# A change to a kernel

A Trainium2 kernel in raw Bass. Each change is traced through the code before it is run; then its result is given, and at the end why.

## The inputs

From the reference program:

~~~python
kernel_name = 'mk_conv_attn_hybrid_d2_conv_nhwc256_r2_672dbb'
~~~

The reference program's inputs, by name, type and shape:

~~~text
x: float32 [4, 32, 32, 128]
L0_conv_v_w: float32 [128, 256]
L0_conv_v_b: float32 [256]
L0_conv_qd_w: float32 [128, 144]
L0_conv_qd_b: float32 [144]
L0_conv_qs_w: float32 [128, 72]
L0_conv_qw_w: float32 [128, 72]
L0_conv_qw_b: float32 [72]
L0_conv_out_w: float32 [256, 128]
L0_conv_out_b: float32 [128]
L0_conv_prior: float32 [1, 1, 1, 1, 9, 2]
L0_conv_dscale: float32 [1, 1, 1, 8, 1, 1]
L1_attn_W_x: float32 [256, 128]
L1_attn_b_x: float32 [256]
L1_attn_W_slice: float32 [32, 32]
L1_attn_b_slice: float32 [32]
L1_attn_W_temp: float32 [1, 32]
L1_attn_b_temp: float32 [1]
L1_attn_W_out: float32 [128, 256]
L1_attn_b_out: float32 [128]
L1_ffn_Wr: float32 [128, 8]
L1_ffn_br: float32 [8]
L1_ffn_ln_g: float32 [8, 128]
L1_ffn_ln_b: float32 [8, 128]
L1_ffn_W1: float32 [8, 128, 512]
L1_ffn_b1: float32 [8, 512]
L1_ffn_W2: float32 [8, 512, 128]
L1_ffn_b2: float32 [8, 128]
~~~

## The kernel

This version passes the check below. Parts that the changes do not touch are left out, as marked.

~~~python
from contextlib import ExitStack
from collections import namedtuple
import concourse.bass as bass
from concourse import mybir
F32 = mybir.dt.float32
I32 = mybir.dt.int32
U32 = mybir.dt.uint32
ALU = mybir.AluOpType
ACT = mybir.ActivationFunctionType
AX = mybir.AxisListType.X
P = 128
B, HH, WW, C = 4, 32, 32, 128
N = HH * WW
NT = N // P
# ... lines 15 to 19 left out
HALF_ROWS = 64
# ... lines 21 to 39 left out
HG, S, DH = 4, 32, 32
LOG_NEG_LOG_EPS = 2.625792
EPS = 1e-5
E, HID = 8, 512
HJ = HID // P
EJ = E * HJ
TOP = 2
# ... lines 47 to 111 left out
xn_ready xt_turned xt_copied router_summed router_chain exp_ready gate_chain gate_done gate_turned
gateT_copied b2_summed b2_added
sort_consts rows_zeroed own_chain ranks_summed rank_chain slots_ready tiles_ready columns_ready rows_sorted
# ... lines 115 to 144 left out
    at = slot - first
    return range(count * at // slots, count * (at + 1) // slots) if 0 <= at < slots else range(0)
def conv_attn_moe(nc, t_in, out):
    x_d = t_in["x"].rearrange("b h w c -> (b h w) c").rearrange("(b t p) c -> b p t c", t=NT, p=P)
    out_d = out.rearrange("b h w c -> (b h w) c").rearrange("(b t p) c -> b p t c", t=NT, p=P)
    with ExitStack() as ctx:
        def sb(name, shape, dt=F32):
            return ctx.enter_context(nc.sbuf_tensor(name, shape, dt))
# ... lines 153 to 158 left out
        sorted_dram = nc.dram_tensor("sorted_rows", [ROWS * P, C], F32, kind="Internal").ap()
        expert_dram = nc.dram_tensor("expert_rows", [ROWS * P, C], F32, kind="Internal").ap()
        values_dram = nc.dram_tensor("group_values", [B, G, N, GC], F32, kind="Internal").ap()
        ident = sb("ident", [P, P])
# ... lines 163 to 165 left out
        wq = sb("wq", [C, COLS])
        wv = sb("wv", [C, G * GC])
# ... lines 168 to 171 left out
        outw = sb("outw", [P, G, C])
        outb_b = sb("outb_b", [P, C])
        boutb_b = sb("boutb_b", [P, C])
# ... lines 175 to 179 left out
        wxT = sb("wxT", [C, 256])
        woutT = sb("woutT", [P, 2, C])
        wt_col = sb("wt_col", [P, 1])
        wc = sb("wc", [C, 2 * P])
        wtc = sb("wtc", [C, 2 * DH])
        wr = sb("wr", [C, E])
        br_b = sb("br_b", [P, E])
        lngT = sb("lngT", [C, E])
# ... lines 188 to 194 stand in the diff
        pos = sb("pos", [P, 2, SET_TILES * K])
        row_i = sb("row_i", [P, 2], I32)
        row_f = sb("row_f", [P, 1])
        pick = sb("pick", [P, NV])
# ... lines 199 to 202 left out
        ones = sb("ones", [P, P])
        earlier = sb("earlier", [P, P])
        before_e = sb("before_e", [P, E, E])
        full_tiles = sb("full_tiles", [P, E])
        x_tok = sb("x_tok", [P, TILES, C])
# ... lines 208 to 215 left out
        at = [0]
        def part(n):
            at[0] += n
            assert at[0] <= REGION, at[0]
            return region[:, at[0] - n:at[0]]
        xwide = part(N + 8)
        xnorm = xwide[:, 0:N]
        xdiff = part(N)
        v_flat = part(NT * G * GC)
        v_sb = v_flat.rearrange("p (t m) -> p t m", t=NT)
        q_flat = part(4 * QN)[0:SETS, :]
        q_all = q_flat.rearrange("p (q g i a k) -> p q g i a k", q=4, g=G, i=NI, a=NA)
        turn_flat = part(G * KINDS * P)
# ... lines 229 to 231 left out
        row_diff = ring_flat[:, G * KINDS * SETS:G * KINDS * SETS + N]
# ... lines 233 to 248 left out
        at[0] = 0
        tn_tok = part(NT * C).rearrange("p (t c) -> p t c", t=NT)
        tnT = part(N)
# ... lines 252 to 255 left out
        woven_slices = slices(part(512), part(512), part(2 * N), part(NT * 256), *(part(2 * P) for _ in range(4)))
        x_flat = xsb[:, :, :, :, :].rearrange("p d s v x -> p (d s v x)")
        y_flat = ysb[:, :, :, :, :].rearrange("p d s u y -> p (d s u y)")
        last_slices = slices(y_flat[:, 0:512], y_flat[:, 512:1024], x_flat[:, 0:2 * N], x_flat[:, 2 * N:4 * N],
                             *(y_flat[:, 1024 + 2 * P * i:1024 + 2 * P * (i + 1)] for i in range(4)))
# ... lines 261 to 267 stand in the diff
        row_marks = part(TOP * NT * E).rearrange("p (c t e) -> p c t e", c=TOP, e=E)
        tile_marks = part(E * E).rearrange("p (i e) -> p i e", e=E)
        owner = part(ROWS * E).rearrange("p (i e) -> p i e", e=E)
        owner_col = part(ROWS * HJ * E).rearrange("p (i j e) -> p i j e", j=HJ, e=E)
        assert at[0] <= REGION - ROWS * C - ROWS * P - 2 * HID
        at[0] = REGION - ROWS * C - ROWS * P - 2 * HID
        xsT = part(ROWS * P).rearrange("p (i n) -> p i n", i=ROWS)
        hT = part(2 * HID).rearrange("p (r j n) -> p r j n", r=2, j=HJ)
        rows_in = region[:, REGION - ROWS * C:REGION].rearrange("p (i c) -> p i c", i=ROWS)
        assert at[0] <= REGION - ROWS * C
        last_rows = x_flat[:, 0:ROWS * C].rearrange("p (i c) -> p i c", i=ROWS)
        last_xsT = x_flat[:, ROWS * C:ROWS * (C + P)].rearrange("p (i n) -> p i n", i=ROWS)
# ... lines 280 to 307 left out
        a_norm = sb("a_norm", [P, 2])
        a_rn = sb("a_rn", [P, 2])
        a_sc = sb("a_sc", [P, 2])
        gate = sb("gate", [P, NT, E])
# ... lines 312 to 317 stand in the diff
        row_no = sb("row_no", [P, 2, TOP * NT], U32)
        reached = sb("reached", [P, ROWS, E + 1])
        owner_f = sb("owner_f", [P, ROWS])
        owner_no = sb("owner_no", [P, 2, ROWS], I32)
# ... lines 322 to 324 left out
        g_w = sb("g_w", [P, 2, TOP, NT])
# ... lines 326 to 330 left out
        g_e = sb("g_e", [P, NT])
        g_den = sb("g_den", [P, NT])
        ps = ctx.enter_context(nc.psum_tensor("ps", [P, 8, 512], F32))
# ... lines 334 to 339 left out
        def pcol(bank, t):
            return ps[:, bank + t // 4, (t % 4) * P:(t % 4 + 1) * P]
# ... lines 342 to 345 left out
        def bank_of(b, use):
            return 6 if b < B - 1 else (4, 2, 0)[use % 3]
# ... lines 348 to 351 left out
        def ring_of(b, i):
            r = i % RING
            return r, b * len(range(r, ROWS, RING)) + i // RING + 1
        def ring_part(b, i, w):
# ... lines 356 to 361 stand in the diff
            return 6 if b else 6 - 2 * h
        def project_bank(ig):
            return 6 if ig < IMAGES_GROUPS - 1 else 4
        def rows_of(ig):
# ... lines 366 to 386 left out
        def _(sp):
            def load(dst, src, which="rest"):
                loads[which] += 1
                sp.dma_start(dst, src).then_inc(s.weights_loaded if which == "rest" else s.conv_weights_loaded, 16)
            def bc(ap, n, rows=P):
                return ap.rearrange("(o n) -> o n", o=1).broadcast_to([rows, n])
            def load_conv_weights():
                nk = G * K
                load(wd_raw, t_in["L0_conv_qd_w"], "conv")
                load(wq[:, 2 * nk:3 * nk], t_in["L0_conv_qs_w"], "conv")
                load(wq[:, 3 * nk:4 * nk], t_in["L0_conv_qw_w"], "conv")
                load(wv[:, :], t_in["L0_conv_v_w"], "conv")
                load(bd_raw, bc(t_in["L0_conv_qd_b"], 2 * nk), "conv")
                load(prior_b[:, :, :].rearrange("p k d -> p (k d)"),
                     bc(t_in["L0_conv_prior"].rearrange("a b c d k x -> (a b c d k x)"), 2 * K), "conv")
                load(dscale_b[:, :], bc(t_in["L0_conv_dscale"].rearrange("a b c g k x -> (a b c g k x)"), G), "conv")
                load(qbias[:, 3 * nk:4 * nk], bc(t_in["L0_conv_qw_b"], nk), "conv")
                load(outb_b[:, :], bc(t_in["L0_conv_out_b"], C), "conv")
                for j in range(4):
                    load(outw[j * GC:(j + 1) * GC, :, :],
                         t_in["L0_conv_out_w"].rearrange("(g c) o -> c g o", g=G), "conv")
                sp.wait_ge(s.constants_made, EARLY_CLEAR)
                load(vbias[0:1, :], bc(t_in["L0_conv_v_b"], G * GC, 1), "conv")
            def load_other_weights():
                load(wx_raw, t_in["L1_attn_W_x"].rearrange("(h p) c -> p h c", p=P))
                load(wout_raw, t_in["L1_attn_W_out"])
                for h in range(HG):
                    load(ws_raw[h * S:(h + 1) * S, :].rearrange("p (j d) -> p j d", j=HG),
                         t_in["L1_attn_W_slice"].rearrange("g (o d) -> g o d", o=1).broadcast_to([S, HG, DH]))
                load(lng, t_in["L1_ffn_ln_g"])
                load(lnb, t_in["L1_ffn_ln_b"])
                load(b1_raw, t_in["L1_ffn_b1"].rearrange("e (j p) -> (e j) p", p=P))
                load(boutb_b[:, :], bc(t_in["L1_attn_b_out"], C))
                load(bx_b[:, :], bc(t_in["L1_attn_b_x"], 256))
                with nc.allow_non_contiguous_dma(reason="bias columns of a few hundred numbers"):
                    load(bx_col[:, :], t_in["L1_attn_b_x"].rearrange("(h p) -> p h", p=P))
                    for h in range(HG):
                        load(bslice_raw[h * S:(h + 1) * S, :], t_in["L1_attn_b_slice"].rearrange("(p o) -> p o", o=1))
                        load(wt_col[h * S:(h + 1) * S, :], t_in["L1_attn_W_temp"].rearrange("o p -> p o"))
# ... lines 426 to 432 stand in the diff
                  .then_inc(s.rows_zeroed, 16)
            def store_values(b):
                sp.wait_ge(s.columns_biased, COLUMN_STEPS * b + 1)
                sp.wait_ge(s.values_copied, (NT - 1) * (b + 1))
# ... lines 437 to 465 left out
            def load_weights(b, i):
# ... lines 467 to 474 left out
                sp.dma_start(ring_part(b, i, 0), t_in["L1_ffn_W1"][bass.ds(e, 1), :, :].rearrange("e d h -> d (e h)"))\
                  .then_inc(ring_loaded[r], 16)
                sp.dma_start(ring_part(b, i, 1).rearrange("p (j d) -> p j d", j=HJ),
                             t_in["L1_ffn_W2"][bass.ds(e, 1), :, :].rearrange("e (j p) d -> p (e j) d", p=P))\
                  .then_inc(ring_loaded[r], 16)
            def load_experts():
                sp.wait_ge(s.out_summed, IMAGES_GROUPS)
                for e in range(E):
                    sp.dma_start(resident[:, e, 0, :], t_in["L1_ffn_W1"][e]).then_inc(s.experts_resident, 16)
                    sp.dma_start(resident[:, e, 1, :].rearrange("p (j d) -> p j d", j=HJ),
                                 t_in["L1_ffn_W2"][e].rearrange("(j p) d -> p j d", p=P))\
# ... lines 486 to 544 left out
        def _(pl):
            pl.memset(ident[:, :], 0.0).then_inc(s.constants_made, 1)
            pl.memset(gn_avg[:, :], 1.0 / GN_GROUP).then_inc(s.constants_made, 1)
            pl.wait_ge(s.constants_made, 2)
            pl.affine_select(out=ident[:, :], in_=ident[:, :], compare_op=ALU.not_equal, fill=1.0, base=0,
# ... lines 550 to 569 left out
            for u in range(NU):
                other = slice((1 - u) * NV * K, (2 - u) * NV * K)
                pl.memset(turn_in[:, :, 2 + u, :, other], 0.0).then_inc(s.constants_made, 1)
            pl.memset(xwide[:, N:N + 8], 0.0).then_inc(s.constants_made, 1)
# ... lines 574 to 579 left out
                    pl.wait_ge(s.constants_made, 18 + q)
                v = head_pick[:, :].rearrange("p (j g) -> p j g", g=S)
                pl.affine_select(out=v, in_=v, compare_op=ALU.not_equal, fill=1.0, base=-32 * q,
                                 pattern=[[-S // HG, HG], [0, S]], channel_multiplier=1).then_inc(s.constants_made, 1)
# ... lines 584 to 589 stand in the diff
            pl.affine_select(out=earlier[:, :], in_=earlier[:, :], compare_op=ALU.is_gt, fill=0.0, base=0,
                             pattern=[[1, P]], channel_multiplier=-1).then_inc(s.sort_consts, 1)
            def sort_rows(b, m):
                c, t = m // NT, m % NT
# ... lines 594 to 617 left out
            def y_distances(ch):
# ... lines 619 to 623 left out
                pl.tensor_tensor(ysb[:, ch % DEPTH, 0:sets, NU - 1, :],
                                 rows_of(ig)[:, 1, first:first + sets].rearrange("p (s o) -> p s o", o=1)
                                 .broadcast_to([P, sets, GRID]),
                                 count[:, :].rearrange("p (o q) -> p o q", o=1).broadcast_to([P, sets, GRID]),
                                 ALU.subtract).then_inc(s.y_away, 1)
            def weigh(ch):
                ig, first, sets = chunk_of(ch)
                pl.wait_ge(s.y_within, ch + 1)
                for u in range(NU):
                    pl.tensor_tensor(ysb[:, ch % DEPTH, 0:sets, u, :], ysb[:, ch % DEPTH, 0:sets, NU - 1, :],
                                     rows_of(ig)[:, 2 + u, first:first + sets].rearrange("p (s o) -> p s o", o=1)
                                     .broadcast_to([P, sets, GRID]), ALU.mult).then_inc(s.y_ready, 1)
# ... lines 636 to 652 left out
        def _(pe):
            later_steps = [later for slot in range(SLOTS) for later in prep_steps(PE_PREP, slot)]
            def prepare(b, step):
# ... lines 656 to 661 left out
                if step == 0:
                    pe.wait_ge(s.x_first_loaded if b == 0 else s.x_rest_loaded, 16 if b == 0 else 16 * (B - 1))
                    for t in range(NT):
                        last = pe.transpose(pcol(6, t), x_tok[:, b * NT + t, :], ident[:, :])
# ... lines 666 to 712 left out
            def turn_weights():
# ... lines 714 to 722 left out
                pe.transpose(ps[:, 7, 2 * P:2 * P + EJ], b1_raw, ident[0:EJ, 0:EJ]).then_inc(s.ffn_turned, 1)
# ... lines 724 to 738 left out
            def products(n):
# ... lines 740 to 743 left out
                for q in range(pairs):
                    for j in range(NJ):
                        col = (before + q) * NJ + j
                        for i in range(NI):
                            rows = slice(HALF_ROWS * i, HALF_ROWS * i + HALF_ROWS)
                            last = pe.matmul(ps[64 * j:64 * j + 64, bank + i, NV * GRID * q:NV * GRID * (q + 1)],
# ... lines 750 to 752 left out
                                             skip_group_check=True)
                last.then_inc(s.a_summed, 1)
            def contract(ig):
# ... lines 756 to 758 left out
                for k in range(xs):
                    for d in range(4):
                        for j in range(4):
                            rows, jc = slice(32 * j, 32 * j + 32), (j + d) % 4
# ... lines 763 to 836 left out
            def attend(b, step):
                woven = b < B - 1
                if step == "turn_tn":
# ... lines 840 to 845 left out
                    for t in range(NT):
                        last = pe.transpose(pcol(bank_of(b, 0), t), tn_tok[:, t, :], ident[:, :])
                    last.then_inc(s.tn_turned, 1)
                elif step == "temps":
                    pe.wait_ge(s.tnT_copied, b + 1)
                    for i in range(4):
                        h, c = i // 2, i % 2
                        last = pe.matmul(ps[32 * i:32 * i + 32, bank_of(b, 3), :], wtc[:, h * DH:(h + 1) * DH],
                                         tnT[:, c * 512:(c + 1) * 512], start=True, stop=True)
                    last.then_inc(s.temps_summed, 1)
                elif step[:-1] == "logits":
# ... lines 857 to 864 left out
                    bank = bank_of(b, 6 + i)
# ... lines 866 to 869 left out
                elif step in ("turn_e0", "turn_e1"):
# ... lines 871 to 877 left out
                    for t in range(NT):
                        last = pe.transpose(pcol(bank_of(b, 10 + h), t), own(b).eT[:, h, t * P:(t + 1) * P], ident[:, :])
                    last.then_inc(s.e_turned, 1)
                elif step == "sums":
                    pe.wait_ge(s.e_copied, 2 * b + 2)
                    for t in range(NT):
                        last = pe.matmul(ps[:, bank_of(b, 12), 0:2 * P], tn_tok[:, t, :], own(b).e_tok[:, t, :],
                                         start=(t == 0), stop=(t == NT - 1))
                    last.then_inc(s.slice_sums, 1)
                elif step == "eid":
                    pe.wait_ge(s.diagonal_made, b + 1)
                    pe.wait_ge(s.sums_copied, b + 1)
                    for h in range(2):
                        both = ps[:, bank_of(b, 12) + 1, h * P:(h + 1) * P]
# ... lines 892 to 894 left out
                elif step == "M":
                    pe.wait_ge(s.bdE_done, b + 1)
                    for h in range(2):
                        last = pe.matmul(ps[:, bank_of(b, 13), h * P:(h + 1) * P], own(b).bdE[:, h, :], woutT[:, h, :],
                                         start=True, stop=True)
                    last.then_inc(s.M_summed, 1)
                elif step == "out":
                    pe.wait_ge(s.M_copied, 2 * b + 2)
                    for t in range(NT):
                        for h in range(2):
                            last = pe.matmul(pcol(bank_of(b, 14), t), own(b).eT[:, h, t * P:(t + 1) * P], own(b).Msb[:, h, :],
                                             start=(h == 0), stop=(h == 1))
                    last.then_inc(s.attn_out, 1)
                elif step == "turn_xt":
                    pe.wait_ge(s.en_chain, 4 * b + 3)
                    pe.wait_ge(s.attn_added, b + 1)
                    for t in range(NT):
                        last = pe.transpose(pcol(bank_of(b, 15), t), tn_tok[:, t, :], ident[:, :])
                    last.then_inc(s.xt_turned, 1)
                elif step == "router":
                    pe.wait_ge(s.xt_copied, b + 1)
                    for t in range(NT):
                        last = pe.matmul(ps[:, bank_of(b, 17), t * E:(t + 1) * E], xtT[:, t * P:(t + 1) * P], wr[:, :],
                                         start=True, stop=True)
                    last.then_inc(s.router_summed, 1)
                elif step == "ranks":
# ... lines 921 to 947 stand in the diff
                pe.wait_ge(s.b2_added, b + 1)
                if q == 0 and b == B - 1:
                    pe.wait_ge(s.hidden_ready, ROWS * b)
                    pe.wait_ge(s.expert_copied, ROWS * b)
                elif q >= 2:
                    pe.wait_ge(s.tiles_scaled, TURNS * b + q - 1)
                for i in range(4 * q, min(4 * q + 4, ROWS)):
                    last = pe.transpose(ps[:, 6 + q % 2, i % 4 * P:(i % 4 + 1) * P], rows_of_tile(b, i), ident[:, :])
# ... lines 956 to 972 left out
            def finish(b, i):
# ... lines 974 to 979 left out
                for j in range(HJ):
                    last = pe.matmul(ps[:, expert_bank(b, i), 0:C], hT[:, i % 2, j, :],
# ... lines 982 to 1047 left out
        def _(act):
            act.wait_ge(s.small_constants, 1)
            def prepare(b, step):
                if step == 0:
                    act.wait_ge(s.x_transposed, b + 1)
                    act.activation(xnorm, two(6), ACT.Copy).then_inc(s.x_copied, 1)
# ... lines 1054 to 1072 left out
                else:
# ... lines 1074 to 1080 left out
                    act.activation(rowstage[:, 2 * h:2 * h + 2, :, :].rearrange("p g r n -> p g (r n)"),
                                   ps[:, bank:bank + 2, 0:KINDS * SETS], ACT.Copy).then_inc(s.rows_copied, 1)
            def turn_weights():
                act.wait_ge(s.weights_turned, 1)
                act.activation(wxT[:, :], ps[:, 6, 0:256], ACT.Copy).then_inc(s.turned_copied, 1)
                act.activation(woutT[:, :, :].rearrange("p h c -> p (h c)"), ps[:, 6, 256:512], ACT.Copy)\
                   .then_inc(s.turned_copied, 1)
                act.wait_ge(s.ffn_turned, 1)
                act.activation(lnbT[:, :], ps[:, 7, P + E:P + 2 * E], ACT.Copy).then_inc(s.ln_cols_copied, 1)
                act.activation(lngT[:, :], ps[:, 7, P:P + E], ACT.Copy).then_inc(s.ln_cols_copied, 1)
                act.activation(ws_bd, ps[:, 7, 0:P], ACT.Copy).then_inc(s.ln_cols_copied, 1)
                act.activation(b1_turned[:, :], ps[:, 7, 2 * P:2 * P + EJ], ACT.Copy).then_inc(s.ln_cols_copied, 1)
            def join_weights():
                act.wait_ge(s.weights_joined, 1)
                act.activation(wc[:, :], ps[:, 6, 0:2 * P], ACT.Copy).then_inc(s.joined_copied, 1)
                act.activation(wtc[:, :], ps[:, 6, 2 * P:2 * P + 2 * DH], ACT.Copy).then_inc(s.joined_copied, 1)
# ... lines 1097 to 1105 left out
            def spread_out(ig):
# ... lines 1107 to 1109 left out
                for m in range(4):
                    j, u = m // 2, m % 2
                    act.activation(osp[:, ig % 2, :, u, :].rearrange("p i (q r) -> p i q r", r=NA)
                                   [:, :, :, NV * j:NV * j + NV],
                                   ps[:, m, 0:NI * AM].rearrange("p (i q v) -> p i q v", i=NI, v=NV),
                                   ACT.Copy).then_inc(s.out_copied, 1)
            def lift(n):
# ... lines 1117 to 1119 left out
                act.activation(asb[:, :, :, first:first + m].rearrange("p x i m -> p i x m"),
                               ps[:, bank:bank + 2, 0:GRID * m].rearrange("p i (m x) -> p i x m", x=GRID),
                               ACT.Copy).then_inc(s.a_lifted, 1)
            def attend(b, step):
# ... lines 1124 to 1126 left out
                elif step == "tnT":
                    act.wait_ge(s.tn_turned, b + 1)
                    act.activation(tnT, two(bank_of(b, 0)), ACT.Copy).then_inc(s.tnT_copied, 1)
                elif step[:-1] == "logits":
# ... lines 1131 to 1135 left out
                    act.activation(own(b).eT[:, h, c * 512:(c + 1) * 512], ps[:, bank_of(b, 6 + i), :], ACT.Identity,
# ... lines 1137 to 1139 left out
                elif step in ("e0", "e1"):
                    h = int(step[-1])
                    act.wait_ge(s.e_turned, 2 * b + h + 1)
                    act.activation(own(b).e_tok[:, :, h * P:(h + 1) * P],
                                   two(bank_of(b, 10 + h)).rearrange("p (t c) -> p t c", t=NT),
                                   ACT.Copy).then_inc(s.e_copied, 1)
                elif step == "sums":
                    act.wait_ge(s.slice_sums, b + 1)
                    act.activation(own(b).sums, ps[:, bank_of(b, 12), 0:2 * P].rearrange("p (h n) -> p h n", h=2),
                                   ACT.Copy).then_inc(s.sums_copied, 1)
                elif step == "M":
                    act.wait_ge(s.M_summed, b + 1)
                    act.wait_ge(s.scale_done, b + 1)
                    for h in range(2):
                        act.activation(own(b).Msb[:, h, :], ps[:, bank_of(b, 13), h * P:(h + 1) * P], ACT.Copy,
# ... lines 1155 to 1161 left out
                elif step == "xt":
                    act.wait_ge(s.xt_turned, b + 1)
                    act.activation(xtT, two(bank_of(b, 15)), ACT.Copy).then_inc(s.xt_copied, 1)
                elif step == "exp":
                    act.wait_ge(s.router_chain, (2 * NT + 2) * (b + 1))
                    act.activation(g_e[:, :], g_d[:, :], ACT.Exp).then_inc(s.exp_ready, 1)
# ... lines 1168 to 1174 stand in the diff
                act.activation(own(b).eT[:, h, :], own(b).eT[:, h, :], ACT.Exp, bias=a_nmax[:, h:h + 1],
                               accum_out=a_sum[:, h:h + 1]).then_inc(s.exp_done, 1)
            def gelu(b, i):
                act.wait_ge(s.hidden_summed, ROWS * b + i + 1)
# ... lines 1179 to 1228 left out
        def _(dve):
            def chain(sem, ins, value):
                ins.then_inc(sem, 1)
                dve.wait_ge(sem, value)
            def along(a, n):
                return a.rearrange("p (m o) -> p m o", o=1).broadcast_to([P, a.shape[1], n])
            def across(a, n):
                return a.rearrange("p (o m) -> p o m", o=1).broadcast_to([P, n, a.shape[1]])
            def small_constants():
# ... lines 1238 to 1250 left out
                dve.tensor_scalar(pos[:, :, :], pos[:, :, :], 1.0, None, ALU.add)
# ... lines 1252 to 1256 left out
                dve.tensor_tensor(pick[:, 1:2], lane[:, 0:1], lane[:, 3:4], ALU.add)
                dve.tensor_tensor(pick[:, 2:3], lane[:, 1:2], past[:, 4:5], ALU.add)
                dve.scalar_tensor_tensor(pick[:, 0:1], lane[:, 2:3], 1.0, past[:, 0:1], ALU.add, ALU.subtract)\
                   .then_inc(s.small_constants, 1)
            def sort_constants():
                dve.wait_ge(s.small_constants, 2)
                dve.tensor_scalar(full_tiles[:, :], count[:, 0:E], float(P), None, ALU.mult)
                dve.tensor_tensor(before_e[:, :, :], along(count[:, 0:E], E), across(count[:, 0:E], E), ALU.is_gt)
            def conv_constants():
# ... lines 1266 to 1269 left out
                for d in range(2):
                    last = dve.tensor_tensor(
                        qbias[:, d * nk:(d + 1) * nk].rearrange("p (g k) -> p g k", g=G),
                        bd_raw.rearrange("p (g k d) -> p d g k", g=G, d=2)[:, d, :, :],
                        prior_b[:, :, d].rearrange("p (o k) -> p o k", o=1).broadcast_to([P, G, K]), ALU.add)
# ... lines 1275 to 1278 left out
            def prepare(b, step):
# ... lines 1280 to 1288 left out
                elif step == 2:
# ... lines 1290 to 1294 left out
                    dve.scalar_tensor_tensor(gn_spread[:, :], gn_diff[:, :], gn_diff[:, :], gn_mv[:, 1:2],
                                             ALU.mult, ALU.add).then_inc(s.spread, 1)
# ... lines 1297 to 1311 left out
                elif step == 16:
                    dve.tensor_tensor(image(b), image(b), outb_b[:, :].rearrange("p (o c) -> p o c", o=1)
                                      .broadcast_to([P, NT, C]), ALU.add).then_inc(s.out_bias_added, 1)
# ... lines 1315 to 1375 left out
            def turn_weights():
# ... lines 1377 to 1379 left out
                dve.tensor_scalar(wt_bd, head_mask[:, :], wt_col[:, :], None, ALU.mult).then_inc(s.setup_done, 1)
            def join_weights():
                dve.wait_ge(s.weights_joined, 1)
                dve.tensor_scalar(bslice_col[:, :], ps[:, 7, 0:2], bslice_raw[:, :], -LOG_NEG_LOG_EPS, ALU.add, ALU.add)
                dve.tensor_tensor(btemp_col[:, :], btemp_col[:, :], ps[:, 7, 2:3], ALU.add).then_inc(s.biases_joined, 1)
# ... lines 1385 to 1395 left out
            def y_ramp(ch, units=None):
# ... lines 1397 to 1401 left out
                else:
                    dve.scalar_tensor_tensor(v, v, 0.0, units.rearrange("p (o q) -> p o q", o=1)
                                             .broadcast_to([P, sets, GRID]), ALU.max, ALU.min).then_inc(s.y_within, 1)
# ... lines 1405 to 1420 left out
            def attend(b, step):
# ... lines 1422 to 1442 left out
                elif step == "bout":
                    dve.wait_ge(s.tile_normalised, b + 1)
                    dve.tensor_tensor(img, img, boutb_b[:, :].rearrange("p (o c) -> p o c", o=1)
                                      .broadcast_to([P, NT, C]), ALU.add).then_inc(s.bout_added, 1)
                elif step == "temps":
                    dve.wait_ge(s.temps_summed, b + 1)
                    chain(s.scale_chain, dve.tensor_scalar(own(b).temp, ps[:, bank_of(b, 3), :], btemp_col[:, :], -0.4,
                                                           ALU.add, ALU.max), 2 * b + 1)
                    chain(s.scale_chain, dve.tensor_scalar(own(b).temp, own(b).temp, 0.4, 0.5, ALU.min, ALU.add), 2 * b + 2)
                elif step == "recip0":
                    dve.reciprocal(own(b).rtemp[:, 0:256], own(b).temp[:, 0:256])
                elif step == "recip1":
                    dve.reciprocal(own(b).rtemp[:, 256:512], own(b).temp[:, 256:512]).then_inc(s.rtemp_ready, 1)
                elif step[:-1] == "logits":
# ... lines 1457 to 1460 left out
                    dve.tensor_tensor(half, half, ps[:, bank_of(b, 6 + i) + 1, :], ALU.mult).then_inc(s.logits_done, 1)
                elif step in ("max0", "max1"):
# ... lines 1463 to 1465 left out
                    dve.tensor_scalar(a_nmax[:, h:h + 1], a_max[:, h:h + 1], -1.0, None, ALU.mult)\
                       .then_inc(s.max_done, 1)
                elif step == "diagonal":
                    dve.wait_ge(s.exp_done, 2 * b + 2)
                    for h in range(2):
                        last = dve.tensor_scalar(own(b).diagonal[:, h, :], ident[:, :], a_sum[:, h:h + 1], None, ALU.mult)
                    last.then_inc(s.diagonal_made, 1)
                elif step == "norms":
                    dve.wait_ge(s.exp_done, 2 * b + 2)
                    chain(s.norm_chain, dve.reciprocal(a_rs[:, :], a_sum[:, :]), 5 * b + 1)
                    chain(s.norm_chain, dve.tensor_tensor(a_norm[:, :], a_sum[:, :], a_rs[:, :], ALU.mult), 5 * b + 2)
                    chain(s.norm_chain, dve.tensor_scalar(a_norm[:, :], a_norm[:, :], 1e-5, None, ALU.add), 5 * b + 3)
                    chain(s.norm_chain, dve.reciprocal(a_rn[:, :], a_norm[:, :]), 5 * b + 4)
                    chain(s.norm_chain, dve.tensor_tensor(a_sc[:, :], a_rs[:, :], a_rn[:, :], ALU.mult), 5 * b + 5)
                    dve.tensor_tensor(a_sc[:, :], a_sc[:, :], a_rs[:, :], ALU.mult).then_inc(s.scale_done, 1)
                elif step == "bdE":
                    dve.wait_ge(s.eid_summed, b + 1)
                    dve.tensor_tensor(own(b).bdE, ps[:, bank_of(b, 12) + 1, 0:256].rearrange("p (h n) -> p h n", h=2),
                                      head_mask[:, :].rearrange("p (o n) -> p o n", o=1).broadcast_to([P, 2, P]),
                                      ALU.mult).then_inc(s.bdE_done, 1)
                elif step == "add":
                    dve.wait_ge(s.attn_out, b + 1)
                    dve.wait_ge(s.bout_added, b + 1)
                    dve.tensor_tensor(img, img, two(bank_of(b, 14)).rearrange("p (t c) -> p t c", t=NT), ALU.add)\
# ... lines 1490 to 1500 left out
                elif step == "normalise1":
                    dve.wait_ge(s.en_std1, b + 1)
                    chain(s.en_chain, dve.reciprocal(norms[:, :, 1], f_sd[:, :]), 4 * b + 2)
                    for t in range(NT):
                        last = dve.tensor_scalar(tn_tok[:, t, :], one(t), norms[:, t, 0:1], norms[:, t, 1:2],
                                                 ALU.subtract, ALU.mult)
# ... lines 1507 to 1517 left out
                elif step == "normalise2":
                    dve.wait_ge(s.en_std2, b + 1)
                    chain(s.en_ready, dve.reciprocal(norms[:, :, 3], f_sd[:, :]), b + 1)
                    for t in range(NT):
                        last = dve.tensor_scalar(xn_tok[:, t, :], tn_tok[:, t, :], norms[:, t, 2:3], norms[:, t, 3:4],
                                                 ALU.subtract, ALU.mult)
# ... lines 1524 to 1528 left out
                elif step == "rows":
# ... lines 1530 to 1532 left out
                elif step == "b2":
                    dve.wait_ge(s.b2_summed, b + 1)
                    dve.tensor_tensor(img, img, two(bank_of(b, 19)).rearrange("p (t c) -> p t c", t=NT), ALU.add)\
                       .then_inc(s.b2_added, 1)
            def find_top(b):
                RC = 2 * NT + 2
                dve.wait_ge(s.router_summed, b + 1)
                chain(s.router_chain, dve.tensor_tensor(
                    rl[:, :, :], ps[:, bank_of(b, 17), 0:NT * E].rearrange("p (t e) -> p t e", e=E),
                    br_b[:, :].rearrange("p (o e) -> p o e", o=1).broadcast_to([P, NT, E]), ALU.add), RC * b + 1)
# ... lines 1543 to 1547 left out
                for t in range(NT):
                    dve.max_index(top_i[:, t, :], top_v[:, t, :], rl[:, t, :]).then_inc(s.router_chain, 1)
                dve.tensor_tensor(g_d[:, :], top_v[:, :, 1], top_v[:, :, 0], ALU.subtract)\
                   .then_inc(s.router_chain, 1)
                dve.wait_ge(s.router_chain, RC * b + 1 + 2 * NT)
# ... lines 1553 to 1571 stand in the diff
                sums = ps[:, bank_of(b, 16), 0:(NT + 1) * E].rearrange("p (t e) -> p t e", e=E)
                dve.wait_ge(s.ranks_summed, b + 1)
                dve.wait_ge(s.sort_consts, 6)
                chain(s.rank_chain, dve.tensor_tensor(tile_marks, along(sums[:, NT, :], E),
                                                      across(full_tiles[:, :], E), ALU.is_gt), RC * b + 1)
                chain(s.rank_chain, dve.tensor_reduce(tile_count[:, :], tile_marks, AX, ALU.add), RC * b + 2)
                chain(s.rank_chain, dve.tensor_tensor(tile_marks, before_e[:, :, :],
                                                      across(tile_count[:, :], E), ALU.mult), RC * b + 3)
                chain(s.rank_chain, dve.tensor_reduce(first_tile[:, :], tile_marks, AX, ALU.add), RC * b + 4)
                chain(s.rank_chain, dve.scalar_tensor_tensor(row_base, across(first_tile[:, :], NT), float(P),
                                                             sums[:, 0:NT, :], ALU.mult, ALU.add), RC * b + 5)
                chain(s.rank_chain, dve.tensor_tensor(
                    row_marks, chosen[:, :, :, :],
                    row_base.rearrange("p (o t) e -> p o t e", o=1).broadcast_to([P, TOP, NT, E]),
                    ALU.mult), RC * b + 6)
                chain(s.rank_chain, dve.tensor_reduce(row_f32[:, :], row_marks
                                                      .rearrange("p c t e -> p (c t) e"), AX, ALU.add), RC * b + 7)
# ... lines 1589 to 1593 left out
                chain(s.rank_chain, dve.tensor_reduce(owner_f[:, :], reached[:, :, 0:E], AX, ALU.add), RC * b + 9)
                dve.tensor_scalar(owner_no[:, b % 2, :], owner_f[:, :], -1.0, None, ALU.add).then_inc(s.tiles_ready, 1)
            def find_columns(b, step):
                CC = 5
                if step == 0:
# ... lines 1599 to 1601 left out
                    chain(s.own_chain, dve.tensor_tensor(one, owner, across(lngT[:, :], ROWS), ALU.mult),
                          CC * b + 2)
                    dve.tensor_reduce(scale_col[:, b % 2, :], one, AX, ALU.add)
                    two_ = owner_col[:, :, 1, :]
                    chain(s.own_chain, dve.tensor_tensor(two_, owner, across(lnbT[:, :], ROWS), ALU.mult),
                          CC * b + 3)
                    chain(s.own_chain, dve.tensor_reduce(shift_col[:, b % 2, :], two_, AX, ALU.add), CC * b + 4)
                elif step == 1:
                    for j in range(HJ):
                        last = dve.tensor_tensor(owner_col[:, :, j, :], owner,
                                                 across(b1_turned[:, :].rearrange("p (e j) -> p e j", j=HJ)[:, :, j],
                                                        ROWS), ALU.mult)
                    chain(s.own_chain, last, CC * b + 5)
                else:
                    dve.tensor_reduce(b1_col[:, b % 2, :, :].rearrange("p i j -> p (i j)"), owner_col
                                      .rearrange("p i j e -> p (i j) e"), AX, ALU.add).then_inc(s.columns_ready, 1)
            def scale_rows(b, q):
# ... lines 1619 to 1621 left out
                for i in range(4 * q, min(4 * q + 4, ROWS)):
                    last = dve.tensor_scalar(turned_rows(b, i), ps[:, 6 + q % 2, i % 4 * P:(i % 4 + 1) * P],
                                             scale_col[:, b % 2, i:i + 1], shift_col[:, b % 2, i:i + 1], ALU.mult, ALU.add)
                last.then_inc(s.tiles_scaled, 1)
            def copy_rows(b, i):
                dve.wait_ge(s.expert_summed, ROWS * b + i + 1)
                dve.tensor_copy(rows_of_tile(b, i), ps[:, expert_bank(b, i), 0:C]).then_inc(s.expert_copied, 1)
# ... lines 1629 to 1637 left out
            def add_rows(b, m):
# ... lines 1639 to 1645 left out
                dve.scalar_tensor_tensor(x1, picked[:, m, :], g_w[:, b % 2, c, t:t + 1], x1, ALU.mult, ALU.add)\
# ... lines 1647 to 1718 left out
~~~

## The check

Each version is built for the chip and then run in the instruction-level simulator with its race detector on. The run must end, and the outputs must be finite and agree with the reference within bounds. A version can fail by a data race, a semaphore race, a deadlock, NaN or inf, wrong values, a read of memory that it has not written, or a refusal by the build. The simulator fills memory that was never written with NaN and refuses most reads of bytes that still belong to an earlier tile.

## Change 1, to the kernel above

~~~diff
--- before.py
+++ after.py
@@ -188,7 +188,7 @@
         lnbT = sb("lnbT", [C, E])
         b1_turned = sb("b1_turned", [P, EJ])
         ring = sb("ring", [P, RING, 2, HID])
-        b2 = sb("b2", [E, C])
+        b2 = sb("b2", [P, C])
         picked = sb("picked", [P, TOP * NT, C])
         eps_col = sb("eps_col", [P, 1])
         width_col = sb("width_col", [P, 1])
@@ -261,7 +261,7 @@
         def own(b):
             return woven_slices if b < B - 1 else last_slices
         at[0] = 0
-        gateT = part(N)[0:E, :]
+        gateT = part(N)[:, 0:4 * P].rearrange("p (h n) -> p h n", n=P)
         xn_tok = part(NT * C).rearrange("p (t c) -> p t c", t=NT)
         xtT = part(N)
         row_base = part(NT * E).rearrange("p (t e) -> p t e", e=E)
@@ -312,6 +312,8 @@
         gate2 = sb("gate2", [P, NT, E])
         chosen = sb("chosen", [P, TOP, NT, E])
         marks = sb("marks", [P, NT + 1, E])
+        by_two = sb("by_two", [P, NT + 2, E])
+        by_four = sb("by_four", [P, NT + 4, E])
         tile_count = sb("tile_count", [P, E])
         first_tile = sb("first_tile", [P, E])
         row_f32 = sb("row_f32", [P, TOP * NT])
@@ -356,6 +358,9 @@
             return ring[:, i % RING, w, :] if b < B - 1 else tail_ring[i % RING][:, w, :]
         ring_loaded = (s.ring_0, s.ring_1, s.ring_2, s.ring_3)
         tiles_loaded = (s.tiles_loaded_0, s.tiles_loaded_1, s.tiles_loaded_2)
+        def gate_strip(t):
+            j = t // 4
+            return slice(32 * j, 32 * j + E), t % 4
         def prep_bank(b, c):
             return 6 if b else 6 - 2 * (c % 2)
         def turn_bank(b, h):
@@ -426,7 +431,8 @@
                 load(btemp_col[:, :], bc(t_in["L1_attn_b_temp"], 1))
                 load(wr[:, :], t_in["L1_ffn_Wr"])
                 load(br_b[:, :], bc(t_in["L1_ffn_br"], E))
-                load(b2[:, :], t_in["L1_ffn_b2"])
+                for j in range(NT // 4):
+                    load(b2[32 * j:32 * j + E, :], t_in["L1_ffn_b2"])
                 sp.wait_ge(s.sort_consts, 5)
                 sp.dma_start(sorted_dram.rearrange("(i p) c -> p i c", p=P),
                              zeros[:, :].rearrange("p (o c) -> p o c", o=1).broadcast_to([P, ROWS, C]))\
@@ -584,6 +590,8 @@
             pl.memset(zeros[:, :], 0.0).then_inc(s.sort_consts, 1)
             pl.memset(ones[:, :], 1.0).then_inc(s.sort_consts, 1)
             pl.memset(earlier[:, :], 1.0).then_inc(s.sort_consts, 1)
+            pl.memset(by_two[:, :, :], 0.0)
+            pl.memset(by_four[:, :, :], 0.0)
             pl.memset(marks[:, :, :], 0.0).then_inc(s.sort_consts, 1)
             pl.memset(reached[:, :, :], 0.0).then_inc(s.sort_consts, 1)
             pl.wait_ge(s.sort_consts, 3)
@@ -921,27 +929,24 @@
                     pe.wait_ge(s.gate_done, b + 1)
                     pe.wait_ge(s.sort_consts, 6)
                     bank = bank_of(b, 16)
-                    pe.matmul(ps[:, bank, 0:(NT + 1) * E], earlier[:, :], marks[:, :, :].rearrange("p t e -> p (t e)"),
+                    pe.matmul(ps[:, bank, 0:(NT + 1) * E], ones[:, :], by_two[:, 1:NT + 2, :].rearrange("p t e -> p (t e)"),
                               start=True, stop=False, skip_group_check=True)
-                    for t in range(NT):
-                        last = pe.matmul(ps[:, bank, (t + 1) * E:(NT + 1) * E].rearrange("p (t e) -> p t e", e=E),
-                                         ones[:, :], marks[:, t:t + 1, :].broadcast_to([P, NT - t, E]),
-                                         start=False, stop=(t == NT - 1), skip_group_check=True)
-                    last.then_inc(s.ranks_summed, 1)
+                    pe.matmul(ps[:, bank, 0:NT * E], earlier[:, :], marks[:, 1:NT + 1, :].rearrange("p t e -> p (t e)"),
+                              start=False, stop=True, skip_group_check=True).then_inc(s.ranks_summed, 1)
                 elif step == "turn_gate":
                     if woven:
                         pe.wait_ge(s.slots_ready, b + 1)
                     bank = bank_of(b, 18)
                     for t in range(NT):
-                        last = pe.transpose(ps[0:E, bank + t // 4, (t % 4) * P:(t % 4 + 1) * P], gate[:, t, :],
-                                            ident[:, :])
+                        rows, h = gate_strip(t)
+                        last = pe.matmul(ps[rows, bank, h * P:(h + 1) * P], gate[:, t, :], ident[:, :], start=True, stop=True)
                     last.then_inc(s.gate_turned, 1)
                 elif step == "b2":
                     pe.wait_ge(s.gateT_copied, b + 1)
                     pe.wait_ge(s.slots_ready, b + 1)
-                    for t in range(NT):
-                        last = pe.matmul(pcol(bank_of(b, 19), t), gateT[:, t * P:(t + 1) * P], b2[:, :],
-                                         start=True, stop=True)
+                    for t in (0, 4, 1, 5, 2, 6, 3, 7):
+                        rows, h = gate_strip(t)
+                        last = pe.matmul(pcol(bank_of(b, 19), t), gateT[rows, h, :], b2[rows, :], start=True, stop=True)
                     last.then_inc(s.b2_summed, 1)
             def turn_rows(b, q):
                 pe.wait_ge(tiles_loaded[q // 2], 16 * (b + 1))
@@ -1168,7 +1173,7 @@
                 elif step == "gateT":
                     bank = bank_of(b, 18)
                     act.wait_ge(s.gate_turned, b + 1)
-                    act.activation(gateT, ps[0:E, bank:bank + 2, :].rearrange("p a n -> p (a n)"), ACT.Copy)\
+                    act.activation(gateT, ps[:, bank, 0:4 * P].rearrange("p (h n) -> p h n", n=P), ACT.Copy)\
                        .then_inc(s.gateT_copied, 1)
             def soften(b, h):
                 act.wait_ge(s.max_done, 2 * b + h + 1)
@@ -1553,19 +1558,25 @@
                 dve.tensor_copy(top_f[:, :, :], top_i[:, :, 0:2])
             def find_gates(b):
                 dve.wait_ge(s.exp_ready, b + 1)
-                chain(s.gate_chain, dve.tensor_scalar(g_den[:, :], g_e[:, :], 1.0, None, ALU.add), 5 * b + 1)
+                chain(s.gate_chain, dve.tensor_scalar(g_den[:, :], g_e[:, :], 1.0, None, ALU.add), 8 * b + 1)
                 if b >= 2:
                     dve.wait_ge(s.rows_added, TOP * NT * (b - 1))
-                chain(s.gate_chain, dve.reciprocal(g_w[:, b % 2, 0, :], g_den[:, :]), 5 * b + 2)
-                chain(s.gate_chain, dve.tensor_tensor(g_w[:, b % 2, 1, :], g_w[:, b % 2, 0, :], g_e[:, :], ALU.mult), 5 * b + 3)
+                chain(s.gate_chain, dve.reciprocal(g_w[:, b % 2, 0, :], g_den[:, :]), 8 * b + 2)
+                chain(s.gate_chain, dve.tensor_tensor(g_w[:, b % 2, 1, :], g_w[:, b % 2, 0, :], g_e[:, :], ALU.mult), 8 * b + 3)
                 for c in range(TOP):
                     last = dve.tensor_tensor(chosen[:, c, :, :], across(count[:, 0:E], NT),
                                              along(top_f[:, :, c], E), ALU.is_equal)
-                chain(s.gate_chain, last, 5 * b + 4)
-                dve.tensor_tensor(marks[:, 0:NT, :], chosen[:, 0, :, :], chosen[:, 1, :, :], ALU.add)
+                chain(s.gate_chain, last, 8 * b + 4)
+                chain(s.gate_chain, dve.tensor_tensor(marks[:, 1:NT + 1, :], chosen[:, 0, :, :], chosen[:, 1, :, :],
+                                                      ALU.add), 8 * b + 5)
+                chain(s.gate_chain, dve.tensor_tensor(by_two[:, 2:NT + 2, :], marks[:, 1:NT + 1, :], marks[:, 0:NT, :],
+                                                      ALU.add), 8 * b + 6)
+                chain(s.gate_chain, dve.tensor_tensor(by_four[:, 4:NT + 4, :], by_two[:, 2:NT + 2, :], by_two[:, 0:NT, :],
+                                                      ALU.add), 8 * b + 7)
+                dve.tensor_tensor(by_two[:, 2:NT + 2, :], by_four[:, 4:NT + 4, :], by_four[:, 0:NT, :], ALU.add)
                 dve.tensor_tensor(gate[:, :, :], chosen[:, 0, :, :], along(g_w[:, b % 2, 0, :], E), ALU.mult)
                 chain(s.gate_chain, dve.tensor_tensor(gate2[:, :, :], chosen[:, 1, :, :], along(g_w[:, b % 2, 1, :], E),
-                                                      ALU.mult), 5 * b + 5)
+                                                      ALU.mult), 8 * b + 8)
                 dve.tensor_tensor(gate[:, :, :], gate[:, :, :], gate2[:, :, :], ALU.add).then_inc(s.gate_done, 1)
             def find_rows(b):
                 RC = 9
~~~

### Trace

1. Hunks in order.
- `b2` grows from [8,128] to [128,128].
- `gateT` becomes [128,4,128], the first 512 columns of the same `part(N)`.
- New SBUF tensors `by_two` [128,10,8] and `by_four` [128,12,8].
- New `gate_strip(t)`: partitions 32j to 32j+7 with j = t//4, column block t%4.
- `b2` is loaded twice, to partitions 0-7 and 32-39, on `weights_loaded`.
- Two Pool memsets with no increment.
- "ranks": two matmuls into `bank_of(b,16)` in place of nine.
- "turn_gate": matmuls against `ident` into one bank, `bank_of(b,18)`.
- "b2": new order of t, operands from partition 0 or 32.
- ACT "gateT": copies `ps[:, bank, 0:512]` on all 128 partitions.
- `find_gates`: `gate_chain` counts 8 per image, `marks` shifts by one, prefix sums are built on DVE.

2. Loads. `load` does `loads[which] += 1`, so the extra DMA is counted; the wait that uses `loads` is left out. `NT // 4` = 2 gives `b2[0:8]` and `b2[32:40]`, exactly the rows that `b2[rows, :]` reads for j = 0, 1. SBUF growth is 320 + 384 bytes per partition, and `b2` keeps 512 bytes per partition.

3. `gate_chain` count. Per image the chained instructions are `g_den`, the reciprocal, `g_w[..1]`, `chosen`, `marks`, `by_two`, `by_four`, `gate2`: eight. For b = 0 the waits are 1 to 8, for b = 1 9 to 16, for b = 3 25 to 32. Each wait equals the running total.

4. Prefix arithmetic. Call tile t's marks m_t, stored at `marks[t+1]`, with `marks[0]` = 0 from the memset. First pass: `by_two[t+2]` = m_t + m_(t-1). Second: `by_four[t+4]` = `by_two[t+2]` + `by_two[t]` = m_t + … + m_(t-3), using `by_two[0:2]` = 0. Third: `by_two[t+2]` = `by_four[t+4]` + `by_four[t]` = m_0 + … + m_t for t up to 7, using `by_four[0:4]` = 0. The pads are never rewritten, so b = 1 to 3 see zeros too.
The first matmul reads `by_two[1:10]`: block 0 is zero, block k is m_0 + … + m_(k-1), block 8 is the total that `sums[:, NT, :]` needs. The second adds `earlier` times m_t to blocks 0 to 7. It has `start=False` and lands on columns 0-63, whose written-bits the first matmul set over columns 0-71, so it accumulates. The sums equal the old ones.

5. DVE neighbours. The third pass writes `by_two[2:10]` after the wait 8b+7, which follows the instruction that read it. It carries no increment, but `gate2` two instructions later does, DVE waits for 8b+8, and the `gate_done` instruction follows. PE "ranks" waits on `gate_done`. The Trainium skill, in "PSUM — Partial Sum Buffer", states that the VectorE queue is strict FIFO. That is queue order only; how the detector credits an earlier instruction through a later increment is not stated there. Across images, the write of `by_two` for b+1 follows `find_rows(b)` and its wait on `ranks_summed` if the call order puts it there; those lines are left out.

6. Pool memsets. Are `by_two` and `by_four` zeroed before DVE reads the pads? They stand just before the `marks` memset (count 4) and carry no increment. The printed DVE wait `sort_consts >= 6` is in `find_rows`, after `find_gates(0)`. DVE newly reads `marks[0]`, `by_two[0:2]` and `by_four[0:4]` in `find_gates`. The old code already wrote `marks` there after the Pool memset, and the line that ordered that is left out. Each Q7 core handles its own partitions in order, so a completed `marks` memset plausibly covers the two before it. This stays open as a possible race, not a shown one.

7. "turn_gate". Banks: 6 for b < 3, and (4,2,0)[18 % 3] = 4 for b = 3. For t = 0 the output is `ps[0:8, bank, 0:128]`, for t = 3 `ps[0:8, bank, 384:512]`, for t = 4 `ps[32:40, bank, 0:128]`, for t = 7 `ps[32:40, bank, 384:512]`. lhsT is `gate[:, t, :]` [128,8], rhs `ident` [128,128], giving gate transposed. Output starts 0 and 32 are legal column positions, and both strips use the same row tile. Each `start=True` clears bits only, and nothing accumulates, so the earlier blocks keep their data. Sixteen partitions are written.

8. ACT "gateT" reads 128 partitions by 512 columns, of which 112 partitions were not written by step 7. Is that unwritten memory? For bank 6, "turn_xt" wrote `pcol(6, t)` for t = 0 to 3, all 128 partitions and 512 columns, in the same image; the router and rank sums then overwrote the low columns. For b = 3, `bank_of(3,15)` = 4, so the same "turn_xt" filled bank 4. `ps` is one tensor for the whole kernel, so no earlier tile owns these bytes. The stale values are finite. They land in rows of `gateT` that "b2" never reads, since it takes rows 0-7 and 32-39 only.

9. Does the wider read or the new write meet another engine? ACT waits on `gate_turned`, incremented by the last matmul; matmuls complete in program order, and earlier PE writes to the bank precede it. For woven images PE waits on `slots_ready` before writing bank 6, which holds the rank sums that `find_rows` reads; the increment of `slots_ready` is left out. For b = 3 the ranks sit in bank 2 and the router sums in bank 0, apart from bank 4. The step now touches one bank instead of two. The next PE write waits on `gateT_copied`. The write into `gateT` now spans 128 partitions of region columns 0-511, which alias `tn_tok`. Its last printed reader is "turn_xt" on PE, ahead of `gate_turned`, and the DVE reads in "normalise2", whose place against `gate_done` is left out; partitions 0-7 already depended on that order.

10. "b2". `pcol(bank, t)` gives bank + t//4. Tiles 0-3 use row tile 0 and bank 6 (b = 3: bank 2); tiles 4-7 use row tile 32 and bank 7 (b = 3: bank 3). The same PSUM page warns that different row tiles must not write one bank together. The order 0,4,1,5,… alternates row tiles, yet each keeps its own bank. lhsT and rhs share a start partition, K = 8, and `gateT[32:40, h]` is tile 4+h. Earlier full-row writes to these banks are behind the `gateT_copied` wait. DVE "b2" reads both banks after `b2_summed`.

11. Weighing. Counts, prefix sums, strips and banks agree, and no fault is certain. The possible one is the unsignalled pair of memsets in step 6, which rests on omitted lines. The riskiest new access is the 128-partition PSUM read in "gateT", closed by `pe.transpose(pcol(bank_of(b, 15), t), …)` having filled that bank and by `act.wait_ge(s.gate_turned, b + 1)`. The version is expected to pass.

Verdict before the run: it passes the check (chance of passing: 66 in 100).

### Result

The version passed the check. It also gave the right result on a Trainium2 chip.

## Why change 1 passed

A near version failed with a data race:

~~~text
PsumBankConflict: PSUM bank conflict (core 0): PE WRITE(ps) and the earlier PE WRITE(ps) both use PSUM bank 6, partitions 0-31, and nothing orders them: the earlier instruction is PE instruction #4138 and engine PE is only synchronized with PE instructions through #4117. PSUM collision: two Tensor Engine matmuls from different row tiles (stationary operands at SBUF partitions 0 and 64, tiling mode 32x128) write the same PSUM bank quadrant (partitions 0-127 and 0-127) without ordering. The PE array runs different row tiles of one tiling mode concurrently; on trn2 this is NRT error 1004 (PSUM_COLLISION) at 4 or more fp32 columns per matmul and silently wrong sums at 1-2 columns.
[cut]
~~~

From that version to this one:

~~~diff
--- before.py
+++ after.py
@@ -262,5 +262,5 @@
             return woven_slices if b < B - 1 else last_slices
         at[0] = 0
-        gateT = part(N)[:, 0:NT // 4 * P].rearrange("p (h n) -> p h n", n=P)
+        gateT = part(N)[:, 0:4 * P].rearrange("p (h n) -> p h n", n=P)
         xn_tok = part(NT * C).rearrange("p (t c) -> p t c", t=NT)
         xtT = part(N)
@@ -360,6 +360,6 @@
         tiles_loaded = (s.tiles_loaded_0, s.tiles_loaded_1, s.tiles_loaded_2)
         def gate_strip(t):
-            j = (2 * t + t // 4) % 4
-            return slice(32 * j, 32 * j + E), t % 4 // 2
+            j = t // 4
+            return slice(32 * j, 32 * j + E), t % 4
         def prep_bank(b, c):
             return 6 if b else 6 - 2 * (c % 2)
@@ -432,5 +432,5 @@
                 load(wr[:, :], t_in["L1_ffn_Wr"])
                 load(br_b[:, :], bc(t_in["L1_ffn_br"], E))
-                for j in range(4):
+                for j in range(NT // 4):
                     load(b2[32 * j:32 * j + E, :], t_in["L1_ffn_b2"])
                 sp.wait_ge(s.sort_consts, 5)
@@ -1174,5 +1174,5 @@
                     bank = bank_of(b, 18)
                     act.wait_ge(s.gate_turned, b + 1)
-                    act.activation(gateT, ps[:, bank, 0:NT // 4 * P].rearrange("p (h n) -> p h n", n=P), ACT.Copy)\
+                    act.activation(gateT, ps[:, bank, 0:4 * P].rearrange("p (h n) -> p h n", n=P), ACT.Copy)\
                        .then_inc(s.gateT_copied, 1)
             def soften(b, h):
~~~

The weakest place is the "b2" step, where consecutive matmuls take `gateT[rows, h, :]` and `b2[rows, :]` from different partition strips. The Trainium skill, in "PSUM — Partial Sum Buffer", states that different row tiles must not write one bank at the same time, and the message says the same.

The line `j = t // 4` keeps the rule, because `pcol` picks its bank as `bank + t // 4`. For b < 3, tiles 0-3 use partition 0 and bank 6, and tiles 4-7 use partition 32 and bank 7. The order 0, 4, 1, 5, … alternates row tiles and banks together.

The near version had `j = (2 * t + t // 4) % 4`, which gives 0, 2, 0, 2 for t = 0 to 3: partitions 0 and 64, all into bank 6 for b < 3. The message names bank 6 and stationary operands at partitions 0 and 64, so #4138 and the later write are likely "b2" for t = 0 and t = 1. That collision on the chip: not run. The code before the change used partitions 0-7 only, one row tile.

The wider "gateT" copy also reads stale rows that "turn_xt" for b = 3, and for b < 3 the rank sums in the low columns, had written, and "b2" never uses those rows. The chip run gave the right result.

The trace in hindsight. Step 10 decided it: it matched each row tile (0, 32) to its own bank (6 and 7; 2 and 3 for b = 3), the property that the near version lacked. Steps 2, 5, 6 and 9 rested on left-out lines: the `loads` wait, the call order of `find_gates` and `find_rows`, the order after the Pool memsets, and `slots_ready`. Step 6 guessed with "plausibly covers". The detector reported no race on the two unsignalled memsets, the unsignalled `by_two` write or the wider `gateT` write, which settles those doubts for the check; some of the lines that order them remain unprinted.

To carry over. When a change moves small-K matmul operands to different 32-partition strips, tabulate the start partition and the PSUM bank for every loop index, and check that matmuls of one tiling mode issued without a wait or an explicit drain between them never share a bank quadrant across row tiles.
